# A change to a kernel

A Trainium2 kernel in raw Bass. Each change is traced through the code before it is run; then its result is given, and at the end why.

## The inputs

The reference program's inputs, by name, type and shape:

~~~text
x: float32 [8, 384, 32, 32]
L0_conv_ln_w: float32 [384]
L0_conv_ln_b: float32 [384]
L0_conv_in_proj_w: float32 [1536, 384]
L0_conv_conv_w: float32 [768, 3]
L0_conv_conv_b: float32 [768]
L0_conv_x_proj_w: float32 [56, 768]
L0_conv_dt_proj_w: float32 [768, 24]
L0_conv_dt_proj_b: float32 [768]
L0_conv_A_log: float32 [768, 16]
L0_conv_D: float32 [768]
L0_conv_out_proj_w: float32 [384, 768]
L0_conv_mlp_w1: float32 [1536, 384]
L0_conv_mlp_b1: float32 [1536]
L0_conv_mlp_w2: float32 [384, 1536]
L0_conv_mlp_b2: float32 [384]
L1_conv_gate_w: float32 [384, 4]
L1_conv_gate_b: float32 [4]
L1_conv_w1: float32 [4, 384, 384]
L1_conv_b1: float32 [4, 384]
L1_conv_w2: float32 [4, 384, 384]
L1_conv_b2: float32 [4, 384]
~~~

## The kernel

This version passes the check below. Parts that the changes do not touch are left out, as marked.

~~~python
from contextlib import ExitStack
from itertools import islice
import numpy as np
import concourse.bass as bass
from concourse import mybir
F32 = mybir.dt.float32
F32R = mybir.dt.float32r
ALU = mybir.AluOpType
ACT = mybir.ActivationFunctionType
AX = mybir.AxisListType
P = 128
NB, C, L = 8, 384, 1024
T = 512
HALVES = L // T
NU = NB * HALVES
# ... lines 16 to 18 left out
E, KTOP = 4, 2
KC, KD, KH = C // P, DI // P, HID // P
CH = T // P
# ... lines 22 to 25 left out
GN_CH = C // 32
NBB = 3
BIAS = (0, 4, KD, 2 * KD)
BIAS_AFTER = {("MU", 0): 0, ("VAR", 0): 1, ("XM", KD - 1): 2}
HH = KH // 2
NDA = 2
NHT = 2
# ... lines 33 to 38 left out
ORDER = ("Y3 Y4 pad:3:0:0 Y5 pad:5:3:11 DT3 GN0 pad:5:19:8 O0 DT4 DT5 O1 O2 MU0 M1.0 M1.1 M1.2 "
         "M1.3 pad:1:6:1 VAR0 M1.4 pad:0:7:3 M1.5 pad:1:0:0 pad:2:4:2 XM0 XM1 XM2 M2.0 pad:3:6:0 "
         "XM3 M2.1 pad:0:9:5 XM4 XM5 M2.2 Z0 Z1 XP0 Z2 M1.6 pad:0:3:0 M1.7 M1.8 M1.9 M1.10 M1.11 "
         "pad:3:14:0 Y0 Y1 pad:3:4:0 M2.3 DT0 M2.4 DT1 pad:0:5:0 Y2 M2.5 DT2 Z3 Z4 CT0 Z5")
LAGS = {"Y.dve": 1, "Y.pool": 2, "Z.act": 4, "O.act": 1, "M1.act": 0, "M2.dve": 1, "MU.dve": 1,
        "MU.act": 3, "VAR.act": 1, "VAR.pool": 6, "XM.act": 0, "XM.pool": 2, "XM.act2": 2,
# ... lines 45 to 79 left out
class Event:
# ... lines 81 to 85 left out
    def inc_by(self, instruction):
        instruction.then_inc(self.sem, self.step)
    def wait(self, eng, unit, i=None, back=0):
        i = self.per_unit - 1 if i is None else i
        if isinstance(unit.n, int) and unit.n < back:
# ... lines 91 to 110 left out
        big = keep("big", [P, 3 * KD, T])
# ... lines 112 to 116 left out
class Experts:
    def __init__(self, a, big, vv):
# ... lines 119 to 125 left out
        at = 0
        views = {}
        for name, width in (("group", KC * C), ("ones", P), ("b1", E * KC), ("b2", KC * E),
                            ("gate_w", KC * E), ("gate_b", E)):
            views[name] = flat(vv)[:, at:at + width]
            at += width
        self.spare = flat(vv)[:, at:]
# ... lines 133 to 150 left out
class Gate:
    def __init__(self, consts, st1, eps):
# ... lines 153 to 161 left out
        self.lg, self.off = take("a b", NT, E), take("a b", NB, E)
# ... lines 163 to 165 left out
    def stats(self, images, bank, dve=None, act=None, pe=None, dv=None, ac=None, pc=None, only=None,
              meanwhile=None):
        group_stats(dve, act, pe, dv, ac, pc, self.mv[:, :, images, :], self.consts.group, bank,
                    self.tmp[:, :, images], self.gn[:, :, images, :], self.eps, "gn1", only=only,
                    meanwhile=meanwhile)
# ... lines 171 to 190 left out
    def offset_dve(self, eng, dv, images, bank):
        nb = images.stop - images.start
        dv.add(eng.tensor_tensor(
            self.off[:, images, :], self.consts.gate_b[:, None, :].to_broadcast([P, nb, E]),
            bank[:, 0:nb * E].rearrange("p (b e) -> p b e", b=nb), ALU.subtract), "off")
# ... lines 196 to 203 left out
    def logits_dve(self, eng, n, bank):
        b = n // HALVES
        src = bank.rearrange("p (c e) -> p c e", c=CH)[:, :, 0:E]
        return eng.tensor_tensor(
            self.lg[:, n * CH:(n + 1) * CH, :], src,
            self.off[:, b:b + 1, :].to_broadcast([P, CH, E]), ALU.add)
class Chain:
    def __init__(self, sem):
        self.sem, self.n, self.at = sem, 0, {}
    def add(self, instruction, mark=None):
        instruction.then_inc(self.sem, 1)
        self.n += 1
        if mark is not None:
            self.at[mark] = self.n
    def own(self, eng):
        eng.wait_ge(self.sem, self.n)
def shared_groups(m):
    first, last = m * P // GN_CH * GN_CH, ((m + 1) * P - 1) // GN_CH * GN_CH + GN_CH - 1
    return range(first // P, last // P + 1)
def group_stats(dve, act, pe, dv, ac, pc, mv, group, bank, tmp, gn, eps, tag, affine=False,
                only=None, meanwhile=None):
# ... lines 225 to 227 left out
    if pe is not None:
        for src, dst, mark in ((mv[:, :, :, 0], mean_ps, "mean"), (tmp, var_ps, "var")):
            if only not in (None, mark):
                continue
            pe.wait_ge(*dv[tag + (" mv" if mark == "mean" else " sq")])
# ... lines 233 to 238 left out
    if dve is not None:
# ... lines 240 to 247 left out
        if meanwhile:
            meanwhile()
# ... lines 250 to 266 left out
def layer0(nc, a, sem, psum, ident, st1, gn0, eps, x_d, x1_d, b_d, big, vv, consts, gate):
    with ExitStack() as ctx:
# ... lines 269 to 284 left out
        xn = sb("xn", [P, 2, KC, T])
# ... lines 286 to 324 left out
        with nc.Block() as block:
            @block.vector
            def _(eng):
# ... lines 328 to 331 left out
                for h in range(HALVES):
                    eng.wait_ge(s_xs[h], 16)
                    for k in range(KC):
                        dv.add(eng.bn_stats(st0[:, k, 0, h, :], xn[:, h, k, :]))
# ... lines 336 to 344 left out
            marks = {k: (dv.sem, v) for k, v in dv.at.items()}
            @block.sync
            def _(eng):
                for h in range(HALVES):
                    eng.dma_start(xn[:, h, :, :], x_d[0, :, :, h * T:(h + 1) * T])\
# ... lines 350 to 359 left out
            def _(eng):
                eng.preload_act_table_set("natural_log_exp_and_others")
# ... lines 362 to 409 left out
        freed = {"Y": ("post", lambda i: (e_yz, i)), "Z": ("mid", lambda i: (e_sz, i)),
                 "GN": ("pre", lambda i: None),
                 "O": ("post", lambda i: (e_t, i)), "M1": ("post", lambda i: (e_ge, i)),
                 "M2": ("post", lambda i: (e_x1, i)), "MU": ("pre", lambda i: (e_ce, KC - 1)),
# ... lines 414 to 432 left out
        s_stat, s_rpe, s_ract = sem("stat_done"), sem("gn_rest_pe"), sem("gn_rest_act")
        s_rpool = sem("gn_rest_pool")
        in_first = [next(q for q, s in enumerate(order) if q % NDB == r and s[0] != "post")
                    for r in range(NDB)]
        rest_pos = max(in_first)
        assert rest_pos > place[("MU", 0)]
# ... lines 439 to 441 left out
        def bank_free(eng, units, name, i):
# ... lines 443 to 447 left out
            if same:
                kind, _, _, (event, at) = same[-1]
                event.wait(eng, units[kind], at)
                return
            for kind, ahead in (("post", -1), ("mid", 0), ("pre", 1)):
                same = [s for q, s in enumerate(order) if q % NDB == pos % NDB and s[0] == kind]
                n = units["step"] - 1 + ahead
                if same and 0 <= n < NU:
                    event, at = same[-1][3]
                    event.wait(eng, Unit(n // HALVES, n % HALVES), at)
# ... lines 458 to 473 left out
        def scan_pool(eng, u, k):
# ... lines 475 to 499 left out
            first = vv[:, k % 2, :, 0]
            e_v.inc_by(eng.tensor_tensor(first, first, hl[:, n, js], ALU.add))
# ... lines 502 to 525 left out
        def last_act(eng, u, k):
            g, n = scan_of(k)
            scanned(eng, u, G3 * k + G3 - 1)
            eng.activation(hl[:, n, G3 * g:G3 * g + G3], hh[:, k % 2, :, T - 1],
                           ACT.Copy).then_inc(s_hl, 1)
        def wait_last(eng, u, k):
            eng.wait_ge(s_hl, u.b * SLOTS + (k + 1))
        def scan_dve(eng, u, k, i):
# ... lines 534 to 537 left out
            elif i == 0 or (u.n == 0 and k == 0):
                e_v.wait(eng, u, k)
            if i == 0:
# ... lines 541 to 546 left out
                elif not u.half and k >= 2:
# ... lines 548 to 554 left out
        def spread_act(eng, u, k, c):
# ... lines 556 to 560 left out
            elif before >= NYS:
# ... lines 562 to 565 left out
            e_sc.inc_by(eng.activation(yq[:, g, :] if n == FIRST else ys[:, before % NYS, :],
                                       ht[c % NHT][:, 0:G3 * P], ACT.Copy,
# ... lines 568 to 589 left out
        def init_act(eng, u, k, c):
# ... lines 591 to 595 left out
            e_in.inc_by(eng.activation(y_part(g, c), ht[c % NHT][:, 0:G3 * P], ACT.Copy,
                                       scale=ct[:, u.half, c, n:n + 1]))
        def scan_pe(eng, u, k, c):
            at = CH * k + c - NHT
            back, last = (0, (at // CH, at % CH)) if at >= 0 else (1, (SLOTS - 1, CH + at))
            if last in INITS:
                e_in.wait(eng, u, INITS.index(last), back=back)
            elif spread(*last):
# ... lines 604 to 612 left out
        def exp_table(eng):
            eng.preload_act_table_set("natural_log_exp_and_others")
# ... lines 615 to 617 left out
        def stream_sync(eng, u, q):
# ... lines 619 to 621 left out
            elif r < 3:
# ... lines 623 to 626 left out
        def stages_of(units):
# ... lines 628 to 660 left out
            def z_stage(j):
                def pe(eng):
                    bank_free(eng, units, "Z", j)
                    for k in range(KC):
                        ins = eng.matmul(bank("Z", j)[:, :], w_in[:, k, DI + j * P:DI + (j + 1) * P],
                                         xn[:, w.half, k, :], start=(k == 0), stop=(k == KC - 1))
# ... lines 667 to 678 left out
            def o_stage(m):
                def pe(eng):
                    if m == 0 and u.n == 0:
                        eng.wait_ge(s_wout, 16)
                    bank_free(eng, units, "O", m)
                    for k in range(KD):
                        if m == 0:
                            e_gt.wait(eng, u, k)
                        ins = eng.matmul(bank("O", m)[:, :], w_out[:, k, m * P:(m + 1) * P],
# ... lines 688 to 691 left out
                def act(eng):
# ... lines 693 to 695 left out
                    e_t.inc_by(eng.activation(tt[:, m, :], bank("O", m)[:, :], ACT.Copy))
                st[("O", m)] = (6, {"pe": (0, pe), "act": (lag("O", m, "act"), act)})
            def m1_stage(m):
                q = m // 2 + (3 if m >= HH else 0)
                def pe(eng):
                    bank_free(eng, units, "M1", m)
# ... lines 702 to 706 left out
                    for k in range(KC):
                        ins = eng.matmul(bank("M1", m)[:, :], w[:, m % 2, k, :], tt[:, k, :],
# ... lines 709 to 712 left out
                def act(eng):
                    for i in batch(m, MB):
# ... lines 715 to 721 left out
                        e_ge.inc_by(eng.activation(hid[:, i % HH, :], bank("M1", i)[:, :], ACT.Gelu,
                                                   bias=b1[:, i:i + 1]))
                    exp_table(eng)
                st[("M1", m)] = (3, {"pe": (0, pe)} | ({"act": (lag("M1", m, "act"), act)} if batch(m, MB) else {}))
# ... lines 726 to 757 left out
            def load_x():
                def sync(eng):
# ... lines 760 to 764 left out
                    e_xin.inc_by(eng.dma_start(xn[:, v.half, :, :], x_half(x_d, v)))
                def act(eng):
                    if v.n == HALVES:
                        eng.wait_ge(s_rpool, 4)
                    e_gb.inc_by(eng.activation(
                        gnb[:, v.half, :, :], gn0[:, :, v.ds(), :].rearrange("p k o s -> p (k o) s"),
                        ACT.Copy))
                    e_gb.wait(eng, v)
                    e_xin.wait(eng, v)
                    for k in range(KC):
                        e_gn.inc_by(eng.activation(
                            xn[:, v.half, k, :], xn[:, v.half, k, :], ACT.Identity,
                            bias=gnb[:, v.half, k, 0:1], scale=gnb[:, v.half, k, 1:2]))
                return sync, act
            def mu_stage():
                def pe(eng):
                    bank_free(eng, units, "MU", 0)
                    e_gn.wait(eng, v)
                    for k in range(KC):
                        ins = eng.matmul(bank("MU", 0)[:, :], mean_w, xn[:, v.half, k, :],
# ... lines 785 to 787 left out
                def dve(eng):
                    e_mu.wait(eng, v)
                    for k in range(KC):
                        e_ce.inc_by(eng.tensor_tensor(xn[:, v.half, k, :], xn[:, v.half, k, :],
                                                      bank("MU", 0)[:, :], ALU.subtract))
                        yield
                def act(eng):
                    e_m2.wait(eng, v, back=3)
                    for k in range(KC):
                        e_ce.wait(eng, v, k)
                        e_sq.inc_by(eng.activation(hid[:, KC + k, :], xn[:, v.half, k, :],
                                                   ACT.Square))
                st[("MU", 0)] = (3, {"pe": (0, pe), "dve": (lag("MU", 0, "dve"), dve),
                                     "act": (lag("MU", 0, "act"), act)})
            def var_stage():
# ... lines 803 to 817 left out
                def pool(eng):
                    e_rs.wait(eng, v)
                    for k in range(KC):
                        e_xh.inc_by(eng.tensor_tensor(xn[:, v.half, k, :], xn[:, v.half, k, :],
# ... lines 822 to 824 left out
            def xm_stage(j):
                def pe(eng):
# ... lines 827 to 830 left out
                    for k in range(KC):
                        ins = eng.matmul(bank("XM", j)[:, :], w_in[:, k, j * P:(j + 1) * P],
                                         xn[:, v.half, k, :], start=(k == 0), stop=(k == KC - 1))
# ... lines 834 to 836 left out
                def act(eng):
                    if j == 0 and v.n == 0:
                        eng.wait_ge(s_bias, 2)
# ... lines 840 to 898 left out
            def xp_stage():
# ... lines 900 to 910 left out
                def act(eng):
# ... lines 912 to 915 left out
                    e_db.inc_by(eng.activation(dbc[0:NX, :], bank("XP", 0)[0:NX, :], ACT.Copy))
# ... lines 917 to 982 left out
            if u:
# ... lines 984 to 993 left out
                for q in range(3, 12):
                    h, r = (q - 3) // 6, (q - 3) % 6
                    at = ("M1", HH * h + 2 * r + 1) if r < 3 else ("M2", KC * h + r - 3)
                    loads[at] = [lambda eng, q=q: stream_sync(eng, u, q)]
# ... lines 998 to 1005 left out
            if v:
# ... lines 1007 to 1016 left out
                loads["first"] = [load]
# ... lines 1018 to 1022 left out
        s_scaled, s_bmm, s_bias = sem("w_in_scaled"), sem("bias_mm"), sem("bias_copied")
        def scale_dve(eng):
# ... lines 1025 to 1040 left out
        def bias_dve(eng):
            eng.wait_ge(s_bmm, 2)
            eng.tensor_copy(b_in[:, 0:KD], psum[1][:, 0:KD]).then_inc(s_bias, 1)
            eng.wait_ge(s_bias, 1)
            eng.tensor_tensor(conv_c[:, :, :], conv_w[:, :, :],
                              b_in[:, 0:KD, None].to_broadcast([P, KD, 3]),
                              ALU.mult).then_inc(s_bias, 1)
        def bias_z_dve(eng):
            eng.wait_ge(s_bmm, 3)
            eng.tensor_copy(b_in[:, KD:2 * KD], psum[1][:, KD:2 * KD]).then_inc(s_bias, 1)
        rv = Chain(sem("gn_rest_dve"))
        rest = (mv0[:, :, 1:NB, :], tmp0[:, :, 1:NB], gn0[:, :, 1:NB, :])
        def stat_load(eng, n):
            if n - HALVES >= len(landing):
                eng.wait_ge(s_stat, n - HALVES - len(landing) + 1)
# ... lines 1056 to 1058 left out
        def stat_dve(eng, n):
# ... lines 1060 to 1063 left out
            ins.then_inc(s_stat, 1)
        def rest_moments(eng):
            eng.wait_ge(s_stat, NU - HALVES)
# ... lines 1067 to 1070 left out
        def rest_marks():
            return {k: (rv.sem, v) for k, v in rv.at.items()}
# ... lines 1073 to 1079 left out
        def rest_stages():
# ... lines 1081 to 1084 left out
            def mean_pe(eng):
                event, at = rest_before
                event.wait(eng, Unit(0, 0), at)
# ... lines 1088 to 1090 left out
            def mean_dve(eng):
                eng.wait_ge(s_rpe, 1)
                rv.add(eng.tensor_scalar(r_gn[:, :, :, 0], mean_ps, -1.0, None, ALU.mult),
                       "rest mean")
            def mean_pool(eng):
                eng.wait_ge(*rest_marks()["rest mean"])
# ... lines 1097 to 1117 left out
            return {("R", "mean"): (0, {"pe": (0, mean_pe), "dve": (1, mean_dve),
                                        "pool": (1, mean_pool)}),
                    ("R", "var"): (0, {"pe": (0, var_pe), "act": (1, var_act),
                                       "pool": (2, var_pool)})}
        def with_rest(entries):
            started = False
            for e in entries:
                if e[0] in ("mid", "pre") and not started:
                    started = True
                    yield ("pre", "R", "mean", None)
                yield e
                if e[0] != "pad" and e[1:3] == ("MU", 0):
                    yield ("pre", "R", "var", None)
# ... lines 1131 to 1137 left out
        places = [xn[:, 0, :, :], xn[:, 1, :, :], xc[:, 0, 0:KC, :], xc[:, 0, KC:2 * KC, :]]
# ... lines 1139 to 1141 left out
        def gate_marks():
            return {k: (gv.sem, v) for k, v in gv.at.items()}
# ... lines 1144 to 1152 left out
        def gate_stages():
            st = {}
            def chain_dve(eng):
# ... lines 1156 to 1160 left out
                gate.stats(images, gbank, dve=eng, dv=gv, ac=(s_gact, 0), pc=(s_gpe, 0))
# ... lines 1162 to 1165 left out
            def mean_pe(eng):
                eng.wait_ge(s_small1, 16 * len(consts.loads))
                gate.stats(images, gbank, pe=eng, dv=gate_marks(), pc=(s_gpe, 0), only="mean")
                yield
            def var_pe(eng):
                gate.stats(images, gbank, pe=eng, dv=gate_marks(), pc=(s_gpe, 0), only="var")
                yield
            def var_act(eng):
                gate.stats(images, gbank, act=eng, ac=(s_gact, 0), pc=(s_gpe, 0))
# ... lines 1175 to 1182 left out
            st[("G", "mean")] = (0, {"pe": (0, mean_pe), "dve": (0, chain_dve)})
            st[("G", "var")] = (0, {"pe": (0, var_pe), "act": (0, var_act)})
            st[("G", "off")] = (0, {"pe": (0, offset_pe), "dve": (0, offset_dve)})
            def logits_stage(n):
                i, j, h = n % 4, n // HALVES, n % HALVES
                def pe(eng):
                    if n:
                        eng.wait_ge(s_egc, n)
                        if n == 2:
                            eng.wait_ge(*gate_marks()["off"])
                        if n > 2:
                            eng.wait_ge(s_elg, n - 2)
                        eng.transpose(gtp[1 - h], gate.glt[:, 1 - h, :], ident[:, :])\
                           .then_inc(s_egt, 1)
                    if n < EARLY * HALVES:
                        eng.wait_ge(s_gx[i], 16 * (n // 4 + 1))
                        eng.wait_ge(s_egs, j + 1)
                        if n >= 2:
                            eng.wait_ge(s_egc, n - 1)
                        gate.logits_pe(eng, glp[h], j % 2, places[i]).then_inc(s_egm, 1)
                    yield
                def act(eng):
                    eng.wait_ge(s_egm, n + 1)
                    if n >= 2:
                        eng.wait_ge(s_egt, n - 1)
                    eng.activation(gate.glt[:, h, :], glp[h][:, 0:P], ACT.Copy)\
                       .then_inc(s_egc, 1)
                def dve(eng):
                    if n:
                        eng.wait_ge(s_egt, n)
                        gate.logits_dve(eng, n - 1, gtp[1 - h]).then_inc(s_elg, 1)
                    if n and n % HALVES == 0 and j + 1 < EARLY:
                        eng.wait_ge(s_egm, n)
                        gate.weights(eng, j + 1, (j + 1) % 2).then_inc(s_egs, 1)
                st[("G", n)] = (0, {"pe": (0, pe), "dve": (0, dve)}
                                | ({"act": (0, act)} if n < EARLY * HALVES else {}))
            for n in range(EARLY * HALVES + 1):
# ... lines 1220 to 1226 stand in the diff
                if e[0] == "pad":
                    continue
                if e[1:3] in after:
                    yield ("post", "G", after[e[1:3]], None)
                elif e[1] in ("M1", "M2"):
                    n = next(logits, None)
                    if n is not None:
                        yield ("post", "G", n, None)
        def parts_of(f, eng):
            parts = f(eng)
            if parts is not None:
                yield from parts
            else:
                yield
        def x_half(d, u):
            s = slice(u.half * T, (u.half + 1) * T)
            return d[u.b, :, :, s]
        def step(eng, name, n):
            posts, scan, pres = (Unit(m // HALVES, m % HALVES) if 0 <= m < NU else None
                                 for m in (n - 1, n, n + 1))
            units = {k: x for k, x in (("post", posts), ("mid", scan), ("pre", pres)) if x}
            units["step"] = n
            st, loads, last_store = stages_of(units)
            entries = plan
            if n == 0:
                st.update(rest_stages())
                entries = list(with_rest(plan))
            if n == NU:
                st.update(gate_stages())
                entries = list(with_gate(plan))
            phase = True if posts and pres else "pre" if pres else "post"
            total = sum(s[0] for s in st.values())
            total += sum(s[1][phase] for s in plan if s[0] == "pad")
            per = total / DENSE_SLOTS
            end = SLOTS + 6
            at = [[] for _ in range(end)]
            pe_parts, done, latest = [], 0.0, 0
# ... lines 1264 to 1270 stand in the diff
                at[0] += between["first"]
            for entry in entries:
                if entry[0] == "pad":
                    pe_parts.append(entry[1][phase])
                    done += pe_parts[-1]
                    continue
                _, sname, i, _ = entry
                if (sname, i) not in st:
                    continue
                work, parts = st[(sname, i)]
                done += work
                slot = min(int((done - 1e-6) / per), SLOTS - 1)
                if name == "pe" and "pe" in parts:
                    pe_parts.append(parts["pe"][1])
                    if n == -1 and (sname, i) in BIAS_AFTER:
                        pe_parts.append(bias_pe(BIAS_AFTER[sname, i]))
                for e, (lag, f) in sorted(parts.items(), key=lambda x: x[0][-1] != "0"):
                    if e.rstrip("02") == "act":
                        act_slot = max(slot + lag, act_slot)
                        if sname in ("Z", "M1") or e == "act2":
                            bursts.add(act_slot + 1)
                    if e.rstrip("02") == name and e != "pe":
                        latest = max(slot + lag, latest)
                        at[latest].append(f)
                if n == -1 and name == "dve":
                    at[latest] += between[sname] if sname in between else ()
                    between[sname] = []
                    at[latest] += list(islice(stats, spare.get((sname, i), 0)))
                if name == "sync":
                    for f in loads.get((sname, i), []):
                        at[end - 1 if f is last_store else slot].append(f)
            if name == "sync":
                at[0][0:0] = loads.get("first", [])
            if n == -1:
                if name == "sync":
                    at[0] += [lambda eng, m=m: stat_load(eng, m)
                              for m in others[len(landing):]]
                if name == "dve":
                    at[end - 1] += [bias_z_dve]
            if n == 0:
# ... lines 1311 to 1321 stand in the diff
                        yield f
                    else:
                        yield from f(eng)
            work_left, spent = run(), 0.0
            def dense_pe(until):
                nonlocal spent
                while spent < until:
                    w = next(work_left, None)
                    if w is None:
                        break
                    spent += w
            queue = []
            def dense_dve(count):
                given = 0
                while queue and given < count:
                    if next(queue[0], StopIteration) is StopIteration:
                        queue.pop(0)
                    else:
                        given += 1
            for k in range(end):
                live = scan and k < SLOTS
                if name == "sync" and k == SLOTS - 1 and pres:
                    for q in range(2):
                        scan_sync(eng, pres, q)
                if name == "sync" and live:
                    if k + 2 < SLOTS:
                        scan_sync(eng, scan, k + 2)
                if name == "pool" and live:
                    if scan.half and k == 0:
                        carried_log(eng, scan, 0)
                    scan_pool(eng, scan, k)
                    if scan.half and k == NS - 4:
                        carried_log(eng, scan, 1)
                    if scan.half and k == NS - 2:
                        carried_state(eng, scan, 1)
                if name == "pool" and scan and 0 <= k - SPREAD_LAG < SLOTS \
                        and spread(k - SPREAD_LAG, CH - 1):
# ... lines 1359 to 1387 left out
                elif name == "dve":
                    queue += [parts_of(f, eng) for f in at[k]]
# ... lines 1390 to 1401 left out
                else:
                    for f in at[k]:
                        f(eng)
        def program(eng, name):
            if name == "act":
                exp_table(eng)
            for n in range(-1, NU + 1):
# ... lines 1409 to 1439 left out
def layer1(nc, a, sem, x1_stored, psum, ident, eps, x1_d, w_d, out_d, consts, big, gate):
    with ExitStack() as ctx:
# ... lines 1442 to 1446 left out
        xg_hi = sb("xg_hi", [P, 2, KC, T], F32R)
        xg_lo = sb("xg_lo", [P, 2, KC, T], F32R)
        hb_hi = sb("hb_hi", [P, 2, KC, T], F32R)
        hb_lo = sb("hb_lo", [P, 2, KC, T], F32R)
        xb = sb("xb", [P, 2, KC, T])
        flat = big[:, :, :].rearrange("p j t -> p (j t)")
        half = 2 * KC * T
        xg = flat[:, 0:half].rearrange("p (h k t) -> p h k t", h=2, k=KC)
# ... lines 1455 to 1457 left out
        extra = sb("extra", [P, 4, T])
# ... lines 1459 to 1461 left out
        first_h = [[extra[:, m, :] for m in range(KC)], [hb[:, 0, m, :] for m in range(KC)],
                   [hb[:, 1, m, :] for m in range(KC)],
                   [extra[:, KC, :], land[:, 4 * T:5 * T], land[:, 5 * T:6 * T]]]
# ... lines 1465 to 1480 left out
        s_gsb, s_gm, s_gc, s_gt, s_lg = (
            sem("gate_weights"), sem("gate_mm"), sem("gate_copied"), sem("gate_T"),
            sem("gate_logits"))
        dv = Chain(sem("b3_dve"))
        last = slice(EARLY, NB)
        glp, gtp = psum[4:6], psum[6:8]
        s_wlo = sem("b3_split_low")
        def ev(name, per_unit, step=1):
            return Event(sem(name), per_unit, step)
        e_lx = [ev(f"x1_load{h}", 1, 16) for h in range(2)]
        e_lw = [ev(f"tw_load{h}", 1, 16) for h in range(2)]
        e_so = [ev(f"out_store{h}", 1, 16) for h in range(2)]
        e_ng, e_nh, e_nl = ev("normed", KC), ev("normed_hi", KC), ev("normed_lo", KC)
        e_cb, e_cf, e_xs = ev("coef_first", E), ev("coef", E), ev("x_bias", 2 * KC)
        e_w1, e_rl, e_hc = ev("w1_mm", E * KC), ev("relu", E * KC), ev("h_coef", E * KC)
        e_hh, e_hl = ev("h_hi", E * KC), ev("h_lo", E * KC)
        e_w2, e_o = ev("w2_mm", E), ev("result", KC)
        hbank, acc = psum[0:4], psum[4:4 + KC]
        def wait_image(event, eng, b, back=0):
            eng.wait_ge(event.sem, b * 16 + (16 - 16 * back))
        def product(eng, bank, which, e, k, m, hi, lo, start, stop):
            w = [t[which][:, e, k, m * P:(m + 1) * P] for t in (w_hi, w_lo)]
            eng.matmul(bank, w[0], hi, start=start, stop=False)
            eng.matmul(bank, w[0], lo, start=False, stop=False)
            return eng.matmul(bank, w[1], hi, start=False, stop=stop)
        def hidden_mm(eng, u, h, q):
            e, m = q // KC, q % KC
            if q >= len(hbank):
                e_rl.wait(eng, u, q - len(hbank))
            else:
                e_rl.wait(eng, u, E * KC + q - len(hbank), back=1)
            for k in range(KC):
                if q == 0:
                    e_nl.wait(eng, u, k)
                mm = product(eng, hbank[q % 4][:, :], 0, e, k, m, xg_hi[:, h, k, :],
                             xg_lo[:, h, k, :], k == 0, k == KC - 1)
            e_w1.inc_by(mm)
        def normalise(eng, name, b, h):
            u = Unit(b, h)
            if name == "dve":
# ... lines 1521 to 1527 stand in the diff
                    e_ng.inc_by(eng.tensor_scalar(xg[:, h, k, :], xb[:, h, k, :], s[0], s[1],
                                                  ALU.subtract, ALU.mult))
                for k in range(KC):
                    e_nh.wait(eng, u, k)
                    e_nl.inc_by(eng.tensor_tensor(xg_lo[:, h, k, :], xg[:, h, k, :],
                                                  xg_hi[:, h, k, :].bitcast(F32), ALU.subtract))
            if name == "act":
                e_w1.wait(eng, u, back=2)
                for k in range(KC):
                    e_ng.wait(eng, u, k)
                    e_nh.inc_by(eng.activation(xg_hi[:, h, k, :], xg[:, h, k, :], ACT.Copy))
        def load_x1(eng, b, h):
            src = slice(h * T, (h + 1) * T)
            e_lx[h].inc_by(eng.dma_start(xb[:, h, :, :], x1_d[bass.ds(b, 1), :, :, src]
                                         .rearrange("o p k l -> (o p) k l")))
        def body(eng, name, b, first=False, last=False):
            for h in range(HALVES):
                u = Unit(b, h)
                begun = first and h == 0
                def hidden(e, m):
                    return first_h[e][m] if begun else hb[:, e % 2, m, :]
                following = (b, 1) if h == 0 else (b + 1, 0)
                if begun or (last and h):
                    following = None
                if name == "sync":
                    if not first:
                        wait_image(e_so[h], eng, b, back=1)
                    src = slice(h * T, (h + 1) * T)
                    if not first:
                        load_x1(eng, b, h)
                    for k in range(KTOP):
                        eng.dma_start(wb[:, h, k, :], w_d[k, bass.ds(b, 1), src].to_broadcast(
                            [P, T])).then_inc(e_lw[h].sem, 16)
                if name == "pe":
                    for e in range(E + 1):
                        if e < E and not begun:
                            for m in range(KC):
                                if KC * e + m >= (AHEAD if first else 0):
                                    hidden_mm(eng, u, h, KC * e + m)
                        if e == 1:
                            e_o.wait(eng, u, back=1)
                        if e >= 1:
                            if begun:
                                eng.wait_ge(s_wlo, E + e)
                            closing = last and h == 1 and e == E
                            for i in range(KC * KC):
                                k, o = (i % KC, i // KC) if closing else (i // KC, i % KC)
                                e_hl.wait(eng, u, KC * (e - 1) + k)
                                mm = product(eng, acc[o][:, :], 1, e - 1, k, o,
                                             hb_hi[:, (e - 1) % 2, k, :],
                                             hb_lo[:, (e - 1) % 2, k, :],
# ... lines 1579 to 1583 left out
                if name == "act":
                    eng.wait_ge(e_lw[h].sem, b * (16 * KTOP) + 16 * KTOP)
                    if begun:
                        eng.wait_ge(s_wlo, 2 * E)
                        eng.wait_ge(*gate_marks()["b2k"])
                    def coef_act(e):
                        e_hc.wait(eng, u, KC * e + KC - 1, back=1)
                        e_cb.inc_by(eng.activation(cf[:, e, :], wb[:, h, 0, :], ACT.Copy,
                                                   scale=pres[:, 0, e:e + 1]))
                    for e in range(1 if begun else E):
                        coef_act(e)
                    for e in range(E):
# ... lines 1596 to 1599 left out
                        for m in range(KC + 1):
                            if m < KC and not begun:
# ... lines 1602 to 1605 left out
                            if m:
                                e_hc.wait(eng, u, KC * e + m - 1)
                                e_hh.inc_by(eng.activation(hb_hi[:, e % 2, m - 1, :],
                                                           hidden(e, m - 1), ACT.Copy))
                        if begun and e + 1 < E:
                            coef_act(e + 1)
                        if e == 2 and following:
                            normalise(eng, name, *following)
                if name == "dve":
# ... lines 1615 to 1619 left out
                    if not begun:
                        for e in range(E):
                            coef_dve(e)
                    for e in range(E):
                        if begun:
# ... lines 1625 to 1628 left out
                                e_rl.wait(eng, u, KC * e + m)
                                e_hc.inc_by(eng.tensor_tensor(
                                    hidden(e, m), hidden(e, m), cf[:, e, :], ALU.mult))
                            if m:
                                e_hh.wait(eng, u, KC * e + m - 1)
                                hi = hb_hi[:, e % 2, m - 1, :].bitcast(F32)
                                e_hl.inc_by(eng.tensor_tensor(
                                    hb_lo[:, e % 2, m - 1, :], hidden(e, m - 1),
                                    hi, ALU.subtract))
                        if e == 0:
                            for k in range(KTOP):
                                for m in range(KC):
                                    if k:
                                        e_xs.wait(eng, u, m)
                                    else:
                                        e_ng.wait(eng, u, m)
                                    e_xs.inc_by(eng.scalar_tensor_tensor(
                                        out=xb[:, h, m, :], in0=wb[:, h, k, :],
                                        scalar=b2k[:, k, m:m + 1],
                                        in1=xb[:, h, m, :],
                                        op0=ALU.mult, op1=ALU.add))
                        if e == 2 and following:
                            normalise(eng, name, *following)
                    if not (last and h):
                        e_w2.wait(eng, u)
                    for k in range(KC):
                        if last and h:
                            eng.wait_ge(s_last, k + 1)
                        e_xs.wait(eng, u, KC + k)
                        e_o.inc_by(eng.tensor_tensor(xb[:, h, k, :], xb[:, h, k, :], acc[k][:, :],
                                                     ALU.add))
                if name == "store" and not (last and h):
                    e_o.wait(eng, u)
                    dst = slice(h * T, (h + 1) * T)
                    e_so[h].inc_by(eng.dma_start(out_d[bass.ds(b, 1), :, :, dst].rearrange(
                        "o p k l -> (o p) k l"), xb[:, h, :, :]))
        def gate_dve(eng):
# ... lines 1666 to 1676 stand in the diff
                dv.add(eng.memset(rk[:, :, i], float(E - 1 - i)))
            split_low(eng, range(E - 1, 2 * E - 2))
            dv.own(eng)
            for h in range(HALVES):
                eng.wait_ge(s_gt, h + 1)
                gate.logits_dve(eng, EARLY * HALVES + h, gtp[h][:, 0:P]).then_inc(s_lg, 1)
            eng.wait_ge(s_lg, HALVES)
            dv.add(eng.tensor_reduce(mx[:, :], lg[:, :, :], AX.X, ALU.max))
            dv.own(eng)
            dv.add(eng.tensor_tensor(lg[:, :, :], lg[:, :, :],
                                     mx[:, :, None].to_broadcast([P, NT, E]), ALU.subtract),
                   "shifted")
            eng.wait_ge(s_act, 2)
            dv.add(eng.tensor_reduce(sm[:, :], lg[:, :, :], AX.X, ALU.add))
            dv.own(eng)
            dv.add(eng.reciprocal(sm[:, :], sm[:, :]))
            dv.own(eng)
            dv.add(eng.tensor_tensor(lg[:, :, :], lg[:, :, :],
                                     sm[:, :, None].to_broadcast([P, NT, E]), ALU.mult))
            dv.own(eng)
            for i in range(E - 1):
                n = E - 1 - i
                dv.add(eng.tensor_tensor(
                    ge[:, i, i + 1:E, :].rearrange("p j t -> p t j"),
                    lg[:, :, i:i + 1].to_broadcast([P, NT, n]), lg[:, :, i + 1:E], ALU.is_ge))
            dv.own(eng)
            for i in range(E - 1):
                n = E - 1 - i
                dv.add(eng.tensor_tensor(
                    rk[:, :, i + 1:E], rk[:, :, i + 1:E],
                    ge[:, i, i + 1:E, :].rearrange("p j t -> p t j"), ALU.add))
                dv.own(eng)
                above = ge_flat[:, (i + 1) * NT:(i + 1 + (n - 1) * (E + 1) + 1) * NT].rearrange(
                    "p (q t) -> p t q", t=NT)[:, :, ::E + 1]
                dv.add(eng.tensor_tensor(rk[:, :, 0:n], rk[:, :, 0:n], above, ALU.subtract))
                dv.own(eng)
            for k in range(KTOP):
# ... lines 1714 to 1727 left out
            dv.add(eng.tensor_tensor(tw[:, 1, :], tw[:, 1, :], tw[:, 0, :], ALU.subtract),
                   "second - first")
# ... lines 1730 to 1751 left out
            normalise(eng, "dve", 0, 1)
            split_low(eng, (2 * E - 2, 2 * E - 1))
        def gate_marks():
            return {k: (dv.sem, v) for k, v in dv.at.items()}
# ... lines 1756 to 1760 left out
            load_x1(eng, 0, 1)
            eng.wait_ge(*gate_marks()["twt"])
            eng.dma_start(w_d.rearrange("k b (c l) -> (k b c) l", l=P), twt[:, :])\
               .then_inc(s_tw, 16)
            eng.wait_ge(s_tw, 16)
            for h in range(HALVES):
                eng.wait_ge(s_gm, h + 1)
        def split_low(eng, which):
            for q in which:
                i, e = q // E, q % E
                eng.wait_ge(s_split, q + 1)
                eng.tensor_tensor(w_lo[i][:, e, :, :], w_raw[i][:, e, :, :],
                                  w_hi[i][:, e, :, :].bitcast(F32),
                                  ALU.subtract).then_inc(s_wlo, 1)
        def split_high(eng, which):
            for q in which:
                i, e = q // E, q % E
                eng.activation(w_hi[i][:, e, :, :], w_raw[i][:, e, :, :],
                               ACT.Copy).then_inc(s_split, 1)
        def first_relu(eng, q):
            e, m = q // KC, q % KC
            if m == 0 and e:
                eng.wait_ge(s_wlo, (E, E, E + 2, E + 2)[e])
            e_w1.wait(eng, Unit(0, 0), q)
            e_rl.inc_by(eng.activation(first_h[e][m], hbank[q % 4][:, :], ACT.Relu,
                                       bias=consts.b1[:, e, m:m + 1]))
        def first_mm(eng, q):
            u, e, m = Unit(0, 0), q // KC, q % KC
            if m == 0:
                eng.wait_ge(s_wlo, e + 1)
            if q >= len(hbank):
                e_rl.wait(eng, u, q - len(hbank))
            for k in range(KC):
                if q == 0:
                    e_nl.wait(eng, u, k)
                mm = product(eng, hbank[q % 4][:, :], 0, e, k, m, xg_hi[:, 0, k, :],
                             xg_lo[:, 0, k, :], k == 0, k == KC - 1)
# ... lines 1798 to 1807 stand in the diff
            split_high(eng, (E + 2, E + 3))
            for q in range(0, 2):
# ... lines 1810 to 1826 stand in the diff
            for h in range(HALVES):
                eng.wait_ge(s_x[h], 16)
# ... lines 1829 to 1850 stand in the diff
        def last_stores(eng):
            u = Unit(NB - 1, 1)
            for k in range(KC):
                e_o.wait(eng, u, k)
                eng.dma_start(out_d[NB - 1, :, k, T:2 * T], xb[:, 1, k, :]).then_inc(s_out, 16)
            eng.wait_ge(s_out, 16 * KC)
        def program(eng, name):
            body(eng, name, 0, first=True)
            with eng.Fori(1, NB - 1) as b:
                body(eng, name, b)
            body(eng, name, NB - 1, last=True)
        with nc.Block() as block:
            @block.vector
            def _(eng):
                gate_dve(eng)
                program(eng, "dve")
            @block.sync
            def _(eng):
                load_x1(eng, 0, 0)
                gate_sync(eng)
                program(eng, "sync")
                last_stores(eng)
            @block.gpsimd
            def _(eng):
                program(eng, "store")
                for h in range(HALVES):
                    eng.wait_ge(e_so[h].sem, 16 * (NB - h))
            @block.scalar
            def _(eng):
                gate_act(eng)
                program(eng, "act")
            @block.tensor
            def _(eng):
                gate_pe(eng)
                program(eng, "pe")
def constants():
    c = np.arange(C)
# ... lines 1888 to 1941 left out
~~~

## The check

Each version is built for the chip and then run in the instruction-level simulator with its race detector on. The run must end, and the outputs must be finite and agree with the reference within bounds. A version can fail by a data race, a semaphore race, a deadlock, NaN or inf, wrong values, a read of memory that it has not written, or a refusal by the build. The simulator fills memory that was never written with NaN and refuses most reads of bytes that still belong to an earlier tile. The race detector takes semaphore waits and drains, with what follows from them, as order. Queue order serves between TensorE's matmuls and transposes, except in the row-tile case below; on another engine it does not order a compute instruction's write after an earlier compute instruction's read, whatever the distance. It also counts as data races, when nothing orders them, two engines on one PSUM bank and 32-partition quadrant, reads included; two matmuls from different row tiles of one tiling mode into one bank and quadrant; and two Pool instructions in which different Q7 cores both read or both write the same 16 partitions, the cores being counted from each operand's start partition. A wait on an engine's compute instruction covers its earlier compute instructions. Most reads of SBUF or PSUM bytes last written under another tensor's name are refused, padding included.

## Change 1, to the kernel above

~~~diff
--- before.py
+++ after.py
@@ -1220,7 +1220,7 @@
                 logits_stage(n)
             return st
         def with_gate(entries):
-            after = {("O", 0): "mean", ("O", 1): "var", ("M1", 0): "off"}
+            after = {("O", 1): "mean", ("O", 2): "var", ("M1", 0): "off"}
             logits = iter(range(EARLY * HALVES + 1))
             for e in entries:
                 yield e
@@ -1264,7 +1264,7 @@
             bursts, act_slot = set(), 0
             others = range(HALVES, NU)
             stats = iter([lambda eng, m=m: stat_dve(eng, m) for m in others])
-            between = {"first": list(islice(stats, 4)), "MU": [scale_dve, next(stats)],
+            between = {"first": list(islice(stats, 3)), "MU": [scale_dve, *islice(stats, 2)],
                        "VAR": [bias_dve, *islice(stats, 3)]}
             spare = {("XM", 2): 1, ("XM", KD - 1): 4, ("DT", 0): 1}
             if n == -1 and name == "dve":
@@ -1311,11 +1311,11 @@
                 if name == "dve":
                     at[0][0:0] = [rest_moments]
                 if name in ("act", "pool"):
-                    eng.wait_ge(s_stat, NU - HALVES)
+                    at[0][0:0] = [lambda eng: eng.wait_ge(s_stat, NU - HALVES)]
                 if name == "pe":
                     eng.wait_ge(s_bias, 3)
                 if name == "act":
-                    eng.wait_ge(s_bias, 3)
+                    at[0].insert(1, lambda eng: eng.wait_ge(s_bias, 3))
             def run():
                 for f in pe_parts:
                     if isinstance(f, int):
@@ -1521,7 +1521,7 @@
                 wait_image(e_lx[h], eng, b)
                 if isinstance(b, int) and b == 0:
                     x1_stored.wait(eng, Unit(NB - 1, 1))
-                    eng.wait_ge(s_wlo, E - 1)
+                    eng.wait_ge(s_wlo, E - 1 if h else 1)
                 e_w1.wait(eng, u, back=2)
                 for k in range(KC):
                     s = [gn1[:, k, bass.ds(b, 1), i] for i in range(2)]
@@ -1666,11 +1666,11 @@
             gate.aggregate(eng, dv, EARLY)
             split_low(eng, (0,))
             gate.stats(last, psum[4], dve=eng, dv=dv, ac=(s_act, 0), pc=(s_pe, 0),
-                       meanwhile=lambda: split_low(eng, (1, 2)))
+                       meanwhile=lambda: normalise(eng, "dve", 0, 0))
             gate.scale(eng, dv, last)
             dv.own(eng)
             gate.weights(eng, EARLY, 0).then_inc(s_gsb, 1)
-            normalise(eng, "dve", 0, 0)
+            split_low(eng, (1, 2))
             eng.wait_ge(s_pe, 3)
             gate.offset_dve(eng, dv, last, psum[6])
             for i in range(E):
@@ -1798,10 +1798,10 @@
             e_w1.inc_by(mm)
         def gate_act(eng):
             split_high(eng, range(E))
+            normalise(eng, "act", 0, 0)
             gate.stats(last, psum[4], act=eng, ac=(s_act, 0), pc=(s_pe, 0))
-            split_high(eng, (E,))
-            normalise(eng, "act", 0, 0)
-            split_high(eng, (E + 1,))
+            split_high(eng, (E, E + 1))
+            eng.preload_act_table_set("natural_log_exp_and_others")
             for h in range(HALVES):
                 eng.wait_ge(s_gm, h + 1)
                 eng.activation(gate.glt[:, h, :], glp[h][:, 0:P], ACT.Copy).then_inc(s_gc, 1)
@@ -1810,17 +1810,19 @@
                 first_relu(eng, q)
             eng.wait_ge(*gate_marks()["shifted"])
             eng.activation(lg[:, :, :], lg[:, :, :], ACT.Exp).then_inc(s_act, 1)
-            for q in range(2, 8):
+            for q in range(2, 6):
                 first_relu(eng, q)
             eng.wait_ge(*gate_marks()["second - first"])
             eng.activation(tw[:, 1, :], tw[:, 1, :], ACT.Exp).then_inc(s_act, 1)
-            first_relu(eng, 8)
+            for q in range(6, 9):
+                first_relu(eng, q)
             normalise(eng, "act", 0, 1)
             for q in range(9, E * KC):
                 first_relu(eng, q)
         def gate_pe(eng):
             marks = gate_marks()
             gate.stats(last, psum[4], pe=eng, dv=marks, pc=(s_pe, 0))
+            first_mm(eng, 0)
             eng.wait_ge(*marks["gm"])
             gate.offset_pe(eng, last, psum[6]).then_inc(s_pe, 1)
             eng.wait_ge(s_gsb, 1)
@@ -1829,22 +1831,21 @@
                 if h == 0:
                     eng.wait_ge(s_act, 1)
                 gate.logits_pe(eng, glp[h], 0, last_x[h]).then_inc(s_gm, 1)
-            first_mm(eng, 0)
             eng.wait_ge(*marks["off"])
             for h in range(HALVES):
                 eng.wait_ge(s_gc, h + 1)
                 eng.transpose(gtp[h][:, 0:P], gate.glt[:, h, :], ident[:, :]).then_inc(s_gt, 1)
-            for q in range(1, 7):
+            for q in range(1, 6):
                 first_mm(eng, q)
             eng.wait_ge(*marks["chosen"])
             eng.matmul(psum[5][:, 0:KTOP * E], consts.ones, pf[:, :, :].rearrange(
                 "p k e -> p (k e)"), start=True, stop=True).then_inc(s_pe, 1)
-            for q in range(7, 9):
+            for q in range(6, 8):
                 first_mm(eng, q)
             eng.wait_ge(*marks["weights"])
             eng.transpose(psum[4][:, 0:P], tw[:, :, :].rearrange("p k t -> p (k t)"),
                           ident[:, :]).then_inc(s_pe, 1)
-            for q in range(9, E * KC):
+            for q in range(8, E * KC):
                 first_mm(eng, q)
             for q in range(AHEAD):
                 hidden_mm(eng, Unit(0, 1), 1, q)
~~~

### Trace

1. The diff, hunk by hunk.
- `after`: the gate mean and var stages move behind O1 and O2. This touches `gbank`, `s_gpe`, `s_gact` and chain `gv`.
- `between`: first 3 stats, then `scale_dve` plus 2, then 3. This touches `s_stat` and the landing buffers.
- Step n == 0: the `s_stat` wait on act and pool, and act's `s_bias` wait, move into `at[0]`.
- `normalise`: the wait on `s_wlo` becomes `E - 1 if h else 1`. This touches `xg` in `big`.
- `gate_dve`: normalise(0,0) runs as `meanwhile`, and `split_low(eng, (1, 2))` moves behind the weights.
- `gate_act`: normalise moves ahead of the stats, a table preload is added, and the relu ranges shift to 2..5 and 6..8.
- `gate_pe`: `first_mm` 0 moves up to right behind the stats, and the ranges become 1..5, 6..7, 8..11.

2. Gate stages. ORDER has `O0 DT4 DT5 O1 O2`. PE now emits O1, mean, O2, var. `var_act` has lag 0 at O2's slot, and `act_slot` is a running maximum, so it follows O0's and O1's copies. Could O2's matmul need a copy queued behind `var_act`? `bank_free` waits on an earlier user of the bank, never on O2 itself. `off` stays at M1.0, behind var. The line that defines `gbank` is left out, but its users keep their relative order. No cycle shows.

3. Stats. The iterator has NU - HALVES = 14 items. Old: 4 + 1 + 3 + 1 + 4 + 1 = 14. New: 3 + 2 + 3 + 1 + 4 + 1 = 14. Sync's later `stat_load` calls already need counts reached only after MU and VAR, so waiting for one more after MU adds no new kind of dependence. `first` loads stay ahead of them. This closes.

4. Step 0 waits. Act: `at[0][0:0] = [stat wait]`, then `insert(1, bias wait)`, so both stand ahead of every stage in `at[0]`. Pool: the slot loop calls `scan_pool(eng, scan, k)` at k = 0, and the printed `f(eng)` loop over `at[k]` comes after it. So pool's first scan instruction is now emitted ahead of the `s_stat >= 14` wait. Does something else order it after the last `bn_stats` on a landing buffer? The last stat is placed at DT0 on VectorE, and scan 0 consumes what the pre stages produced. The waits of `scan_pool` and the list `landing` are left out, so this stays open and is not counted as found.

5. Layer 1 queues, as a deadlock question. DVE: low(0), stats, normalise(0,0), scale, weights, low(1,2), offset, low(3,4,5). Act: high(0..3), normalise, stats, high(4,5), preload, glt copies, high(6,7), relu 0 and 1. DVE normalise waits for `e_nh`, which act gives before its stats part. Act waits for `e_ng`, which DVE gives inside `meanwhile`. PE's mm 0 needs `s_wlo >= 1` and `e_nl`, both available. Relu 2..5 need mm 2..5, which PE issues before `chosen`. Mm 6 needs relu 2 and `s_wlo >= 3`. Relu 6 stands behind the second Exp and needs `s_wlo >= 6`, given by low(3,4,5). Mm 8 stands behind `weights`, which needs that second Exp, issued before relu 6. No cycle.

6. What does the changed `s_wlo` wait protect? `xg = flat[:, 0:half]`, with half = 2*3*512 = 3072 floats of `big`. Half 0 is 0:1536: k=0 at 0:512, k=1 at 512:1024, k=2 at 1024:1536. `big` is `[P, 3 * KD, T]`, KD = 6 (XM0..XM5), so 18*512 = 9216 floats. One raw expert matrix is KC*C = 3*384 = 1152 floats. Two layers' worth of four is 8*1152 = 9216, exactly `big`. The line placing `w_raw` is left out, so the placement has to be tested against the waits.

7. Test of the placement q*1152 from the start of `big`:
- `xg` in full, 0:3072, touches q=0 (0:1152), q=1 (1152:2304) and q=2 (2304:3456). The old wait was E - 1 = 3. It fits.
- `first_h[1]` is `hb[:, 0]`. If `hb` follows `xg`, that is 3072:4608, ending with q=3. `first_relu` waits for E = 4. It fits.
- `first_h[2]` is `hb[:, 1]`, 4608:6144, touching q=4 and q=5. The wait is E + 2 = 6. It fits.
Three constants and the total agree, so the placement is strongly supported though not printed.

8. Half 0 under it. k=0 writes inside q=0. k=1 writes 512:1024, inside q=0. k=2 writes 1024:1536, of which 1152:1536 belongs to q=1, its first 384 floats (expert 1, k = 0). The new wait, `s_wlo >= 1`, covers only low(0). Half 1, 1536:3072, touches q=1 and q=2, and its wait of 3 remains right.

9. Who still reads q=1? Two readers:
- Act, `split_high(eng, range(E))`, second trip: activation from `w_raw[0][:, 1, :, :]`, incrementing `s_split` to 2.
- DVE, `split_low(eng, (1, 2))`, now issued behind `gate.weights`, hence after the normalise writes.
Could DVE be ordered after act's second split by another wait? low(0) waits for `s_split >= 1`, which only covers q=0. `gate.stats` on act is now queued behind act's normalise, so nothing from it can have arrived. The `e_nh.wait` in normalise does follow all four splits, but it stands after all three `e_ng` writes. `x1_stored` concerns layer 0's stores. So the k=2 `tensor_scalar` on DVE and act's read of q=1 have no semaphore between them.

10. Before the change, DVE emitted low(1,2) before normalise and waited for 3. That needed `s_split >= 3`, so act's reads of q=0..2 were complete. The change removes both orders. A fortunate schedule would still leave low(1) subtracting w_hi from normalised activations, making `w_lo` of expert 1 wrong. The write over data still to be read is therefore certain on DVE itself, and the unordered pair with act is met earlier.

11. Other new accesses. Mm 0 writes `psum[0]`, while the stats use `psum[4]` and the offset `psum[6]`, so no bank is shared. The preload of the exp/ln set costs time only: the Trainium skill's ScalarE LUT page puts exp and ln in that set. Normalise(0,0) reads `gn1` of image 0, one of the EARLY images, finished in layer 0.

12. Weighing. The riskiest change is the wait of 1 for half 0 with low(1,2) moved behind it: 1536 floats are written while only 1152 are released. Under the placement the old constants imply, the race detector should report the VectorE write of `xg` k=2 against ScalarE's read of expert 1's raw weights, ahead of any wrong output. The remaining doubt is the unprinted `w_raw` line. Step 4's pool order is a second, weaker candidate of the same kind. The forecast is a data race.

Verdict before the run: it fails with a data race (chance of passing: 17 in 100).

### Result

The version failed with a data race.

~~~text
RaceCondition: Single-core race (core 0)
WRITE(big) without proper synchronization with prior op READ(big) which is Activation instruction #3498, but this WRITE is only synchronized with Activation instructions through #3497.
Prior Instruction I-39604 : ACT Activation out=[dt.float32r@we0_hi_set+1152:[[4608, 128], [1, 1152]]] in=[dt.float32@big_set+1152:[[9216, 128], [1, 1152]], 0, 1, 0] func=ActivationFunctionType.Copy  update:S[b3_split]++1
Current Instruction I-38630 : DVE TensorScalarPtr out=[dt.float32@big_set+1024:[[9216, 128], [1, 512]]] in=[dt.float32@xb_set+1024:[[3072, 128], [1, 512]], dt.float32@vv_set+1424:[[3072, 128], [2, 1]], dt.float32@vv_set+1425:[[3072, 128], [2, 1]]] op0=AluOpType.subtract reverse0=False op1=AluOpType.mult reverse1=False apply_transpose=False is_tensor_scalar_addr=False is_scalar_tensor_tensor=False is_tensor_tensor_scan=False negate_second_output=False  update:S[normed]++1
~~~

## Trying a fix

Steps 8 and 9 found it: the READ at `big_set+1152` is act's second split, and the WRITE at `big_set+1024`, width 512, is `xg` k=2. This repair finishes expert 1's low split before normalise(0,0) and counts it; only expert 2's may stay behind.

~~~diff
--- before.py
+++ after.py
@@ -1522,5 +1522,5 @@
                 if isinstance(b, int) and b == 0:
                     x1_stored.wait(eng, Unit(NB - 1, 1))
-                    eng.wait_ge(s_wlo, E - 1 if h else 1)
+                    eng.wait_ge(s_wlo, E - 1 if h else 2)
                 e_w1.wait(eng, u, back=2)
                 for k in range(KC):
@@ -1665,5 +1665,5 @@
         def gate_dve(eng):
             gate.aggregate(eng, dv, EARLY)
-            split_low(eng, (0,))
+            split_low(eng, (0, 1))
             gate.stats(last, psum[4], dve=eng, dv=dv, ac=(s_act, 0), pc=(s_pe, 0),
                        meanwhile=lambda: normalise(eng, "dve", 0, 0))
@@ -1671,5 +1671,5 @@
             dv.own(eng)
             gate.weights(eng, EARLY, 0).then_inc(s_gsb, 1)
-            split_low(eng, (1, 2))
+            split_low(eng, (2,))
             eng.wait_ge(s_pe, 3)
             gate.offset_dve(eng, dv, last, psum[6])
~~~

`split_low` of expert 1 waits for `s_split` at 2, so both reads of 1152:2304 precede the writes up to 1536. Expert 2 starts at 2304, outside half 0. The low splits keep their order and total, so later `s_wlo` counts hold. Act issues its first four high splits first, so no cycle arises. The run got through layer 0 up to this write, which weighs against a fault there; a hidden one later in layer 1 remains possible. Chance of passing: 85 in 100.

The patched version passed the check.

The run confirms that expert 1's raw weights were the fault; the patched version was not run on a chip. The patch cures it, giving up the change's delay of expert 1's low split. "only expert 2's may stay behind" holds for the moved pair: q=3 to 7 stay behind too. The wait of 2 also holds back k=0 and k=1, which lie in q=0; expert 1's low split and that wait could stand just before k=2.

## Why change 1 failed

The deciding rule is the check's: semaphore waits order two engines, and a wait on an engine's compute instruction covers its earlier compute instructions, not a later one. VectorE's `eng.wait_ge(s_split, q + 1)` in `split_low` orders act's high splits, so before the change the low splits of experts 1 and 2, issued ahead of `normalise(eng, "dve", 0, 0)`, protected the raw weights.

A chip would be harmed. By the code's order, `split_low` for expert 1 reads 384 floats already replaced by activations, so `w_lo` is wrong even if ScalarE finished in time (not run). The Trainium skill's overview also calls unsynchronised concurrent access to the same memory a real hazard.

The trace in hindsight. Steps 8 and 9 decided it and hold. Step 7's placement was inferred because the `w_raw` line is left out; the message confirms it for expert 1 and for the size of `big`, while the remaining matrices rest on the constants. Step 2 gives `act_slot` as the reason for the place of `var_act`; that is false, since the list is chosen by `latest`, also a running maximum, and `var_act` is appended behind O2's copy as well. Step 3's remark on `stat_load` rested on the unprinted length of `landing`. Step 4 found pool's first scan emitted ahead of its `s_stat` wait and left open whether another wait orders it. The patched version keeps those lines, so the check accepts them; its pass does not settle the chip.

To carry over. When a wait count is lowered or a reader is moved behind an aliasing write, lay out both tensors' element ranges and check that the write is still ordered after every read of the data it replaces, on the other engine and on the writer's own.
